# A change to a kernel

A Trainium2 kernel in raw Bass. Each change is traced through the code before it is run; then its result is given, and at the end why.

## The inputs

From the reference program:

~~~python
kernel_name = 'mk_decoder_preln_d2_seqx_r8_6d664f'
~~~

The reference program's inputs, by name, type and shape:

~~~text
x: float32 [2, 512, 128]
ctx_768: float32 [2, 77, 96]
L0_attn_cons_vec: float32 [16]
L0_attn_Wq: float32 [128, 128]
L0_attn_bq: float32 [128]
L0_attn_Wk: float32 [128, 128]
L0_attn_bk: float32 [128]
L0_attn_Wv: float32 [128, 128]
L0_attn_bv: float32 [128]
L0_attn_cg_W: float32 [128, 16]
L0_attn_cg_b: float32 [16]
L0_attn_am_W: float32 [16, 16]
L0_attn_am_b: float32 [16]
L0_attn_ca_Win: float32 [128, 384]
L0_attn_ca_bin: float32 [384]
L0_attn_ca_Wout: float32 [128, 128]
L0_attn_ca_bout: float32 [128]
L0_attn_mc_Win: float32 [128, 384]
L0_attn_mc_bin: float32 [384]
L0_attn_mc_Wout: float32 [128, 128]
L0_attn_mc_bout: float32 [128]
L0_attn_Wo: float32 [128, 128]
L0_attn_bo: float32 [128]
L0_xattn_Wq: float32 [128, 128]
L0_xattn_bq: float32 [128]
L0_xattn_Wk: float32 [96, 128]
L0_xattn_bk: float32 [128]
L0_xattn_Wv: float32 [96, 128]
L0_xattn_bv: float32 [128]
L0_xattn_Wo: float32 [128, 128]
L0_xattn_bo: float32 [128]
L0_ffn_centroids: float32 [8, 128]
L0_ffn_routing_bias: float32 [8]
L0_ffn_Wfc_r: float32 [8, 512, 128]
L0_ffn_Wproj_r: float32 [8, 128, 512]
L0_ffn_Wfc_sh: float32 [2, 512, 128]
L0_ffn_Wproj_sh: float32 [2, 128, 512]
L1_attn_qkv_w: float32 [384, 128]
L1_attn_qkv_b: float32 [384]
L1_attn_proj_w: float32 [128, 128]
L1_attn_proj_b: float32 [128]
L1_xattn_Wq: float32 [128, 128]
L1_xattn_bq: float32 [128]
L1_xattn_Wk: float32 [96, 128]
L1_xattn_bk: float32 [128]
L1_xattn_Wv: float32 [96, 128]
L1_xattn_bv: float32 [128]
L1_xattn_W1: float32 [128, 256]
L1_xattn_b1: float32 [256]
L1_xattn_W2: float32 [256, 128]
L1_xattn_b2: float32 [128]
L1_ffn_Wg: float32 [16, 128]
L1_ffn_W1: float32 [16, 128, 128]
L1_ffn_W2: float32 [16, 64, 128]
L1_ffn_Ws1: float32 [128, 256]
L1_ffn_Ws2: float32 [128, 128]
~~~

## The kernel

This version passes the check below. Parts that the changes do not touch are left out, as marked.

~~~python
from contextlib import ExitStack
import numpy as np
import concourse.bass as bass
from concourse import mybir
F32 = mybir.dt.float32
BF16 = mybir.dt.bfloat16
F32R = mybir.dt.float32r
ALU = mybir.AluOpType
ACT = mybir.ActivationFunctionType
AX = mybir.AxisListType
P = 128
D = 128
NB, S = 2, 512
NT = NB * S // P
TPB = S // P
HALF = 512
CTX_LEN, CTX_D = 77, 96
# ... lines 18 to 23 left out
class Sems:
    def __init__(self, nc, ctx):
        self.nc, self.ctx, self.made = nc, ctx, {}
    def __call__(self, name):
# ... lines 28 to 38 stand in the diff
    def __call__(self, ins):
        self.n += 1
        ins.then_inc(self.sem, 1)
        self.eng.wait_ge(self.sem, self.n)
class LayerNorm:
    def __init__(self, K, tag, banks=(0, 1)):
        self.K, self.tag, self.banks = K, tag, banks
# ... lines 46 to 54 left out
        K, nc = self.K, self.K.nc
        nc.scalar.activation(K.warm[:, :], K.eps[:, :], ACT.Sqrt)
    def stats(self, dve, b):
        K, nc = self.K, self.K.nc
# ... lines 59 to 64 left out
        K, nc = self.K, self.K.nc
# ... lines 66 to 73 left out
        K, nc = self.K, self.K.nc
# ... lines 75 to 81 left out
        K, nc = self.K, self.K.nc
# ... lines 83 to 87 left out
        K, nc = self.K, self.K.nc
# ... lines 89 to 96 left out
        K, nc = self.K, self.K.nc
# ... lines 98 to 112 left out
    def __init__(self, q, k, v, rows, heads, hd, b, key_tiles, q0, k0, out, scale, width, mparts, after=()):
# ... lines 114 to 116 left out
        self.after = after
# ... lines 118 to 133 left out
        row, h0 = self.rows + part, self.heads[0]
# ... lines 135 to 173 left out
        row = 32 * (self.first + j)
        return self.q[row:row + 32, self.strip, t0:t0 + n]
    def k_at(self, j, t0, n, more):
        row = 32 * (self.first + j)
        return self.k[row:row + 32, self.strip, t0:t0 + n]
    def max_rows(self, part):
        row = 32 * self.first + 8 * (3 - self.strip) + part
        return self.by_tile(self.q[row:row + 32 * (self.G - 1) + 1:32, self.strip, self.q0:self.q0 + S])
class Attention:
# ... lines 183 to 188 left out
    def __init__(self, K, tag, jobs, lead, lead_blocks, probs, osb, negmax, prologue=(), extras=None, held=(), evacuate_on_vector=False,
                 busy=(0, 0, 7), within=0):
        self.evacuate_on_vector, self.within = evacuate_on_vector, within
        self.K, self.jobs, self.lead, self.lead_blocks = K, jobs, lead, lead_blocks
# ... lines 193 to 243 left out
    def _schedule(self, extras, held):
        order, jobs = self.order, self.jobs
        todo, late = list(self.group_end), []
# ... lines 247 to 310 left out
        before = self.free_at[step][0]
# ... lines 312 to 323 left out
    def tensor(self, pe):
        K, nc, ps = self.K, self.K.nc, self.K.ps
        for step in self.order:
# ... lines 327 to 334 left out
            if kind == "A":
# ... lines 336 to 342 left out
                for half in range(2):
                    bank = self.bank_of[step] + half
                    q0 = job.q0 + tiles[half % len(tiles)] * P
                    for at, size, rows, keys in job.products(heads[half], q0):
                        last = nc.tensor.matmul(ps[:, bank, at:at + size], rows, keys, start=True, stop=True,
                                                skip_group_check=True)
# ... lines 349 to 392 left out
    def vector(self, dve):
        nc, ps = self.K.nc, self.K.ps
        turned = 0
        for step in self.order:
# ... lines 397 to 401 left out
            if kind == "A":
# ... lines 403 to 414 left out
                nc.vector.tensor_reduce(
                    maxima, scores,
                    AX.X, ALU.max, negate=True).then_inc(self.a_max_done, 1)
# ... lines 418 to 445 left out
        nc, ps = self.K.nc, self.K.ps
# ... lines 447 to 492 left out
class Stacks:
    def __init__(self, K, tag, items, slots, bufs, bank):
        self.K, self.items, self.slots, self.bank = K, items, slots, bank
# ... lines 496 to 504 left out
        self.v_done = K.sem(f"{tag}_v_done")
# ... lines 506 to 508 left out
        return sum(bool(test(it)) for it in self.items[:n + 1])
# ... lines 510 to 512 left out
        it = self.items[n]
# ... lines 514 to 526 left out
        it, slot = self.items[n], self._m(n) % self.slots
# ... lines 528 to 536 left out
        K, nc, it = self.K, self.K.nc, self.items[n]
# ... lines 538 to 546 left out
    def act_first(self, act, n):
        K, nc, it = self.K, self.K.nc, self.items[n]
# ... lines 549 to 551 left out
        product = K.ps[:, self.bank(n), 0:cols]
        if it["kind"] == "gate":
# ... lines 554 to 557 left out
            nc.scalar.activation(K.gate[:, 0:cols], product, ACT.Sigmoid, bias=it["bias"]).then_inc(self.gate_done, 1)
# ... lines 559 to 566 left out
        nc.scalar.activation(full, product, ACT.Identity, bias=it["bias"]).then_inc(self.f_by_act, 1)
        nc.scalar.activation(self._part(n, 0), product, ACT.Identity, bias=it["bias"]).then_inc(self.part1_done, 1)
    def act_second(self, act, n):
        nc, it = self.K.nc, self.items[n]
# ... lines 571 to 574 left out
    def dve_read(self, dve, n):
        K, nc, it = self.K, self.K.nc, self.items[n]
        bank = self.bank(n)
        if it["kind"] == "v":
# ... lines 579 to 584 left out
            last.then_inc(self.v_done, 1)
# ... lines 586 to 614 left out
        it = self.items[n]
# ... lines 616 to 620 left out
        places, row, hd, count = [], 0, it["hd"], it["parts"]
# ... lines 622 to 628 left out
        it = self.items[n]
# ... lines 630 to 651 left out
def interleaved(nc, out, w, moving, sides):
    size = P // sides
    for s in range(sides):
        last = nc.tensor.matmul(out[s * size:(s + 1) * size], w[:, s::sides], moving, start=True, stop=True,
                                skip_group_check=True)
# ... lines 657 to 659 left out
class Region:
    SIZE = 49152
    def __init__(self, sb):
        self.sb, self.users = sb, 0
    def tiles(self, user, *tiles):
        with ExitStack() as own:
            made = [self.sb(f"{user}_{i}", list(shape), dt, own) for i, (shape, dt) in enumerate(tiles)]
        return made
    def keep(self):
# ... lines 669 to 673 left out
def three_passes(nc, out, weights, moving, start, stop):
    for i, (a, b) in enumerate(PASSES):
        last = nc.tensor.matmul(out, weights(a), moving(b), start=(start and i == 0), stop=(stop and i == 2),
                                skip_group_check=True)
# ... lines 678 to 685 left out
def keep_busy(K, bank, count):
    for _ in range(count):
        K.nc.tensor.matmul(K.ps[:, bank, 3 * P:4 * P], K.squares[:, 0, :], K.squares[:, 1, :], start=True, stop=True,
                           skip_group_check=True)
def turn_tiles(nc, pe, K, src, bank0, ready, sem, first=0, count=NT):
# ... lines 691 to 705 left out
def decoder_kernel(nc, A, out):
    ctx = ExitStack()
    with ctx:
        K = Kernel()
        K.nc = nc
        K.sem = Sems(nc, ctx)
        def sb(name, shape, dt=F32, where=ctx):
            return where.enter_context(nc.sbuf_tensor(name, shape, dt))
        K.ps = ctx.enter_context(nc.psum_tensor("ps", [P, 8, 512], F32))
        K.x_tok = sb("x_tok", [P, NT, D])
        K.h_ft = sb("h_ft", [P, NB * S])
        K.xn = sb("xn", [P, NT, D])
        K.stats = sb("stats", [P, NT, 6])
        K.mv = sb("mv", [P, NT, 2])
        K.std = sb("std", [P, 2, NT])
        K.eps = sb("eps", [P, 1])
        K.warm = sb("warm", [P, 1])
        K.ident = sb("ident", [P, P])
        K.inv = sb("inv", [P, 64])
        K.by_strip = sb("columns_by_strip", [P, len(COLUMNS)])
        K.gate = sb("gate", [P, HALF])
        y_ft = sb("y_ft", [CTX_D, NB * CTX_LEN])
        tok_a = sb("tok_a", [P, NT, D])
        ft_a = sb("ft_a", [P, NB * S])
        W, col, row = {}, {}, {}
# ... lines 731 to 735 left out
        K.squares = squares_sb
# ... lines 737 to 752 left out
        x_loaded, w_loaded, ffn0_loaded, rest_loaded = (K.sem(n) for n in (
            "x_loaded", "w_loaded", "ffn0_loaded", "rest_loaded"))
# ... lines 755 to 758 left out
        quant_tiles = region.tiles(
# ... lines 760 to 762 left out
        cross_tiles = region.tiles("crossing", ([P, 2, NB * S], F32), ([P, NB * S], F32R), ([P, NB * S], F32R))
        silu_tiles = region.tiles("silu", ([P, 2, NB * S], F32), ([P, 6, 512], F32), ([P, 9, 2, 256], F32R),
# ... lines 765 to 770 stand in the diff
                      (W["L0_ffn_centroids"], "L0_ffn_centroids"), (W["L1_ffn_Wg"], "L1_ffn_Wg"),
# ... lines 772 to 777 stand in the diff
        ws2 = sb("ws2", [P, D])
        xw1 = sb("xw1", [D, 256])
        xw2 = sb("xw2", [P, 2, D])
        keep = ("ffn0_loaded", "rest_loaded", "f1_stored")
        Q = QuantTiles(K, sb)
        X = CrossTiles(K, sb, W, row, y_ft)
# ... lines 784 to 792 stand in the diff
            cross_attention_heads(K, sb, st, W, X, tok_a, nc, cross_tiles[1:], tail)
        with ExitStack() as st:
            experts_silu(K, sb, st, W, w2, ws2, out, nc, Q, hid, tail)
CAUSAL_W = 0.7
META_W = (0.9 - 0.8) / 0.2 * 0.3
class GatedAttention(Attention):
    lead_growth = 4
    FILL_BANK = 6
    def __init__(self, K, stk, stk_prologue, bufs, jobs, lead, prologue, extras, held, W, col, row, wide):
        self.wide = wide
        self.own_bank = {wide.TURN: 4, wide.Q: 5, wide.SCORES: 7}
        self.stk, self.stk_prologue, self.W, self.col, self.row = stk, stk_prologue, W, col, row
        self.tok_a, self.tok_b, self.ft_a, self.c_ft = bufs[3:]
# ... lines 806 to 834 left out
        K, nc, ps, bank = self.K, self.K.nc, self.K.ps, self.bank_of.get(step)
# ... lines 836 to 891 left out
    def extra_vector(self, dve, step):
        K, nc = self.K, self.K.nc
# ... lines 894 to 903 left out
        product = K.ps[:, self.bank_of[step], :]
# ... lines 905 to 937 left out
def gated_attention(K, sb, st, A, W, col, row, packed, tok_a, ft_a, w_ident, x_loaded, w_loaded, gated_tiles, wide, wfc, wproj,
# ... lines 939 to 954 left out
    def q_or_k(kind, w, b, stack, hd, parts, h=None, **more):
        weights, bias = W["L0_attn_" + w][:, :], "L0_attn_" + w.replace("W", "b")
        items.append(dict(kind=kind, w=weights, sides=PAIR_SIDES if parts == 3 else 1,
                          bias=(col_at if parts == 3 else col)[bias], h=h or K.h_ft, t0=b * S, cols=S, s0=0,
# ... lines 959 to 1022 left out
    last_gated = max(u for u, j in enumerate(jobs) if j.out is tok_a)
    extras["after", ("E", last_gated, 0)] = [("F", last_gated, 0), ("F", last_gated, 1)]
    X = WideCross
# ... lines 1026 to 1038 left out
    bufs = (*attention_buffers(sb, "0", st), tok_a, tok_b, ft_a, c_ft)
# ... lines 1040 to 1049 left out
    att.late_loaded = (late_loaded, 16 * (len(packed) - 3))
    squares = packed[0][0]
# ... lines 1052 to 1058 stand in the diff
            sp.dma_start(squares[:, 0:FIRST_SQUARES, :], A["squares"][:, 0:FIRST_SQUARES, :]).then_inc(w_loaded, 16)
            for tile, name in packed[1:4]:
                src = A[name] if tile.shape[0] == A[name].shape[0] else A[name].broadcast_to(list(tile.shape))
                sp.dma_start(whole(tile), src).then_inc(w_loaded, 16)
            sp.dma_start(squares[:, FIRST_SQUARES:, :], A["squares"][:, FIRST_SQUARES:, :]).then_inc(late_loaded, 16)
            for tile, name in packed[4:]:
                src = A[name] if tile.shape[0] == A[name].shape[0] else A[name].broadcast_to(list(tile.shape))
                sp.dma_start(whole(tile), src).then_inc(late_loaded, 16)
            att.sync(sp)
        @block.scalar
# ... lines 1069 to 1078 left out
        @block.gpsimd
        def _(pool):
            made = Chain(pool, w_ident)
            made(nc.gpsimd.memset(K.eps[:, :], EPS))
            made(nc.gpsimd.memset(K.ident[:, :], 0.0))
            made(nc.gpsimd.affine_select(out=K.ident[:, :], in_=K.ident[:, :], compare_op=ALU.not_equal, fill=1.0,
                                         base=0, pattern=[[-1, P]], channel_multiplier=1))
            fill_stack(nc.gpsimd, k16, 1).then_inc(made_k, 1)
            filled = Chain(pool, made_v)
# ... lines 1088 to 1094 left out
        @block.tensor
# ... lines 1096 to 1106 left out
        @block.vector
        def _(dve):
# ... lines 1109 to 1115 left out
            summed = Chain(dve, gate_sum)
# ... lines 1117 to 1120 left out
            dve.wait_ge(ln.turned, NT)
            nc.vector.tensor_copy(K.h_ft[:, HALF:2 * HALF], K.ps[:, ln.banks[1], :]).then_inc(ln.h_by_dve, 1)
# ... lines 1123 to 1129 stand in the diff
        @block.scalar
        def _(act):
            att.scalar(act)
        @block.tensor
        def _(pe):
            att.tensor(pe)
        @block.vector
        def _(dve):
            att.vector(dve)
def add_product(nc, dve, K, bank0, bias_row, done, added):
    for b in range(NB):
        tiles = K.x_tok[:, b * TPB:(b + 1) * TPB, :]
        nc.vector.tensor_tensor(tiles, tiles, bias_row.unsqueeze(1).broadcast_to([P, TPB, D]),
# ... lines 1143 to 1149 left out
class WideCross:
    NORM, TURN, Q, SCORES, PROBS, VALUES, OUT, STATS2, TURN2, LOW, KV = range(11)
    SCALE = 16.0 ** -0.5
    def __init__(self, K, sb, W, col, row, y_ft, tok_a, ft_a, h2):
        self.K, self.W, self.col, self.row, self.y_ft = K, W, col, row, y_ft
        self.tok_a, self.ft_a, self.h2 = tok_a, ft_a, h2
# ... lines 1156 to 1159 left out
        self.n = {x: K.sem("x0_" + x) for x in (
            "kv_done", "k_out", "v_out", "q_done", "q_out", "s_done", "max_done", "shifted", "exp_done", "sum_done",
# ... lines 1162 to 1174 left out
    def tensor(self, pe, b, i, bank):
        K, nc, n, W = self.K, self.K.nc, self.n, self.W
# ... lines 1177 to 1187 left out
        elif i == self.Q:
            pe.wait_ge(self.ln.h_ready, b + 1)
            nc.tensor.matmul(K.ps[:, bank, :], W["L0_xattn_Wq"][:, :], K.h_ft[:, half], start=True, stop=True) \
                .then_inc(n["q_done"], 1)
        elif i == self.SCORES:
            pe.wait_ge(n["k_out"], 1)
            pe.wait_ge(n["q_out"], b + 1)
            for t in tiles:
                last = nc.tensor.matmul(K.ps[:, bank, t * keys:(t + 1) * keys], self.q(b)[:, t * P:(t + 1) * P],
                                        self.k[:, b * keys:(b + 1) * keys], start=True, stop=True,
                                        skip_group_check=True)
# ... lines 1199 to 1219 left out
    def scalar(self, act, b, i, bank):
        K, nc, n = self.K, self.K.nc, self.n
        half = slice(b * S, (b + 1) * S)
        if i == self.KV:
            act.wait_ge(n["kv_done"], 1)
            nc.scalar.activation(self.k[:, :], K.ps[:, bank, 0:NB * CTX_LEN], ACT.Identity,
                                 bias=self.col["L0_xattn_bk"]).then_inc(n["k_out"], 1)
# ... lines 1227 to 1230 left out
        elif i == self.Q:
            act.wait_ge(n["q_done"], b + 1)
# ... lines 1233 to 1240 left out
        elif i == self.VALUES:
            act.wait_ge(n["o_done"], b + 1)
            nc.scalar.copy(self.ft_a[:, half], K.ps[:, bank, :]).then_inc(n["o_out"], 1)
# ... lines 1244 to 1248 left out
    def vector(self, dve, b, i, bank):
        K, nc, n, red = self.K, self.K.nc, self.n, self.red
# ... lines 1251 to 1261 left out
        elif i == self.SCORES:
            scores = K.ps[:, bank, 0:TPB * CTX_LEN].rearrange("p (t k) -> p t k", k=CTX_LEN)
            dve.wait_ge(n["s_done"], b + 1)
            nc.vector.tensor_reduce(red[:, 0, t], scores, AX.X, ALU.max).then_inc(n["max_done"], 1)
# ... lines 1266 to 1269 left out
        elif i == self.PROBS:
            dve.wait_ge(n["exp_done"], b + 1)
            nc.vector.tensor_reduce(red[:, 1, t], self.probs(b), AX.X, ALU.add).then_inc(n["sum_done"], 1)
# ... lines 1273 to 1297 left out
def top2(nc, dve, K, sb, st, tag, E, keys):
    chain = Chain(dve, K.sem(tag + "_top2"))
# ... lines 1300 to 1322 left out
class QuantTiles:
    BANK = (2, 4, 6)
# ... lines 1325 to 1327 left out
        self.bias = sb("qkv_bias", [1, 3, D])
        self.ones_row = sb("ones_row", [1, 512])
# ... lines 1330 to 1343 left out
        chain(ops.affine_select(out=live, in_=live, compare_op=ALU.is_ge, fill=0.0, base=0,
                                pattern=[[-32, 4], [-8, 4]], channel_multiplier=1))
        chain(ops.affine_select(out=live, in_=live, compare_op=ALU.is_ge, fill=0.0, base=7,
                                pattern=[[32, 4], [8, 4]], channel_multiplier=-1))
        chain(ops.affine_select(out=ones, in_=ones, compare_op=ALU.is_ge, fill=0.0, base=-24,
                                pattern=[[-32, 4], [8, 4]], channel_multiplier=1))
        chain(ops.affine_select(out=ones, in_=ones, compare_op=ALU.is_ge, fill=0.0, base=25,
                                pattern=[[32, 4], [-8, 4]], channel_multiplier=-1))
# ... lines 1352 to 1358 left out
        for which in range(2):
# ... lines 1360 to 1369 left out
class CrossTiles:
    def __init__(self, K, sb, W, row, y_ft):
        keys = NB * CTX_LEN
        self.K, self.W, self.row, self.y_ft = K, W, row, y_ft
# ... lines 1374 to 1378 left out
        self.n = {x: K.sem("kx_" + x) for x in ("made", "projected", "full", "first", "second", "v_out", "stacked")}
    def bias(self, name):
# ... lines 1381 to 1384 left out
        ops, chain = self.K.nc.gpsimd, Chain(pool, self.n["made"])
# ... lines 1386 to 1391 left out
    def project(self, pe, bank):
        K, nc, keys = self.K, self.K.nc, NB * CTX_LEN
        interleaved(nc, K.ps[:, bank, 0:keys], self.W["L1_xattn_Wk"], self.y_ft[:, :], STRIP_SIDES) \
            .then_inc(self.n["projected"], 1)
        for b in range(NB):
            nc.tensor.matmul(K.ps[0:CTX_LEN, bank, 256 + b * D:256 + (b + 1) * D],
                             self.y_ft[:, b * CTX_LEN:(b + 1) * CTX_LEN], self.W["L1_xattn_Wv"][:, :], start=True,
                             stop=True, skip_group_check=True).then_inc(self.n["projected"], 1)
    def first_parts(self, act, bank):
        K, nc = self.K, self.K.nc
        act.wait_ge(self.n["projected"], 3)
        product, bias = K.ps[:, bank, 0:NB * CTX_LEN], self.bias("L1_xattn_bk")
        nc.scalar.activation(self.full[:, :], product, ACT.Identity, bias=bias).then_inc(self.n["full"], 1)
        nc.scalar.activation(self.parts[:, HIGH, :], product, ACT.Identity, bias=bias).then_inc(self.n["first"], 1)
# ... lines 1406 to 1410 left out
    def values(self, dve, bank):
        K, nc = self.K, self.K.nc
        dve.wait_ge(self.n["made"], self.MADE)
        dve.wait_ge(self.n["first"], 1)
        bias = self.row["L1_xattn_bv"][0:CTX_LEN, :].rearrange("p (h d) -> p h d", d=8)
        for b in range(NB):
            product = K.ps[0:CTX_LEN, bank, 256 + b * D:256 + (b + 1) * D]
            nc.vector.tensor_tensor(self.v[0:CTX_LEN, b, 0, :, 0:8], product.rearrange("p (h d) -> p h d", d=8), bias,
                                    ALU.add).then_inc(self.n["v_out"], 1)
    def load(self, sp):
        n, loads = self.n, 0
        sp.wait_ge(n["made"], 5)
        for c, (_, part) in enumerate(PASSES):
            sp.wait_ge(n[("first", "second")[part]], 1)
            for j in range(4):
                for b in range(NB):
                    sp.dma_start(as_f32(self.k[32 * j + c:32 * j + 32:4, :, j, b * CTX_PAD:b * CTX_PAD + CTX_LEN]),
                                 as_f32(self.parts[32 * j:32 * j + 32, part, b * CTX_LEN:(b + 1) * CTX_LEN])) \
                        .then_inc(n["stacked"], 16)
                    loads += 1
        sp.wait_ge(n["stacked"], 16 * loads)
def experts_gelu(K, sb, st, W, A, routing_b, wfc, wproj, h2, ffn0_loaded, nc, Q, X, weights, columns_sb, wide, ft_a, col,
                 row, late, rest_loaded):
    E, NS, FT = 8, 2, 4
    SLOTS, LAG, WS = 6, 3, 3
    hid = sb("hid", [P, SLOTS, 512], F32, st)
    wfc2 = sb("wfc2", [P, WS, 2, 512], F32R, st)
    comb = sb("comb", [P, NT, E], F32, st)
# ... lines 1439 to 1449 left out
    run, chain, number = top2(nc, nc.vector, K, sb, st, "f0", E, keys[:, :, :])
# ... lines 1451 to 1462 left out
    BIAS_AT = 48
    CROSS_AT = 56
    NEXT_STD_AT, NEXT_AT = 46, M - 8
    meta = slice(S, 2 * S)
    mixed = K.xn[:, TPB:NT, :].rearrange("p t d -> p (t d)")
    def y_bank(g):
        return g % 2
    def tiles_of(b):
        return slice(b * TPB, (b + 1) * TPB)
    def cut_high(act, k):
        if k >= WS:
            act.wait_ge(n["fc_done"], FT * (k - WS + 1))
        nc.scalar.copy(wfc2[:, k % WS, HIGH, :], wfc[:, work[k][0], :]).then_inc(n["w_high"], 1)
    def cut_low(dve, k):
# ... lines 1477 to 1483 stand in the diff
                for i in range(b * TPB, (b + 1) * TPB):
                    nc.tensor.matmul(K.ps[:, 7, i * E:(i + 1) * E], K.h_ft[:, i * P:(i + 1) * P],
                                     W["L0_ffn_centroids"][:, :], start=True, stop=True,
                                     skip_group_check=True).then_inc(n["raw_done"], 1)
# ... lines 1488 to 1499 left out
            def proj(m):
# ... lines 1501 to 1505 left out
                for i in range(TPB):
                    last = nc.tensor.matmul(K.ps[:, y_bank(g), i * P:(i + 1) * P], hid[:, m % SLOTS, i * P:(i + 1) * P],
                                            wproj[:, FT * e + f, :], start=(f == 0 and i == 0), stop=(f == FT - 1),
                                            skip_group_check=True)
                last.then_inc(n["hid_used"], 1)
            raw_scores(0)
            nc.tensor.matmul(K.ps[:, 6, :], W["L0_attn_mc_Wout"][:, :], ft_a[:, meta], start=True, stop=True) \
                .then_inc(n["meta_done"], 1)
            for m in range(M + LAG):
                if m < M:
                    fc(m)
                if m == 2:
                    pe.wait_ge(n["attended"], 1)
                    for t in range(TPB):
                        last = nc.tensor.matmul(K.ps[:, MIX_BANK, t * P:(t + 1) * P],
                                                ft_a[:, S + t * P:S + (t + 1) * P], W["L0_attn_Wo"][:, :], start=True,
# ... lines 1522 to 1557 left out
        def _(act):
# ... lines 1559 to 1570 left out
            for m in range(M):
# ... lines 1572 to 1590 left out
                if m == BIAS_AT + 1:
# ... lines 1592 to 1595 left out
                    nc.scalar.copy(Q.bias[:, 2, :], K.ps[0:1, 6, 2 * P:3 * P]).then_inc(n["bias_out"], 1)
# ... lines 1597 to 1620 left out
        def _(sp):
            for tile, name in zip(late, ("L1_ffn_W1", "L1_ffn_W2", "L1_ffn_Ws1", "L1_ffn_Ws2", "L1_xattn_W1",
                                         "L1_xattn_W2")):
                sp.dma_start(tile[:, :] if len(tile.shape) == 2 else tile[:, :, :], A[name]).then_inc(rest_loaded, 16)
            X.load(sp)
        @block.vector
        def _(dve):
# ... lines 1628 to 1661 left out
            def x_ends(b):
                dve.wait_ge(next_ln.h_ready, b + 1)
                half = K.h_ft[:, b * S:(b + 1) * S]
                nc.vector.tensor_reduce(Q.ends[:, 0, b:b + 1], half, AX.X, ALU.min, negate=True).then_inc(n["ends"], 1)
                nc.vector.tensor_reduce(Q.ends[:, 1, b:b + 1], half, AX.X, ALU.max).then_inc(n["ends"], 1)
# ... lines 1667 to 1750 left out
    def column(self, which, a=0):
        return self.tile[:, which, a:a + 1]
    def reduce(self, chain, src, a=0):
        chain(self.nc.vector.tensor_reduce(self.column(self.NEG_MIN, a), src, AX.X, ALU.min, negate=True))
        return self.nc.vector.tensor_reduce(self.column(self.MAX, a), src, AX.X, ALU.max)
    def follow(self, chain, ends=None):
# ... lines 1757 to 1762 left out
        chain(vec.scalar_tensor_tensor(out=low, in0=neg_min, scalar=-1.0, in1=inv, op0=ALU.mult, op1=ALU.mult))
# ... lines 1764 to 1778 left out
    def rounded(self, chain, dst, src, a=0):
# ... lines 1780 to 1787 left out
        self.K = K
# ... lines 1789 to 1799 left out
class Spread:
    def __init__(self, K, tag, bank, w, tops, ones):
        self.K, self.bank, self.n, self.tops, self.ones = K, bank, 2 * w, tops, ones
# ... lines 1803 to 1806 left out
    def tensor(self, pe, ends):
        K, nc, n = self.K, self.K.nc, self.n
# ... lines 1809 to 1811 left out
        nc.tensor.matmul(K.ps[:, self.bank, P:P + n], self.ones[0:n, :], self.tops[0:n, 1:1 + n], start=True,
                         stop=True, skip_group_check=True).then_inc(self.spread, 1)
    def vector(self, dve, chain):
        K, nc, n = self.K, self.K.nc, self.n
        dve.wait_ge(self.turned, 1)
        chain(nc.vector.tensor_reduce(self.tops[0:n, 0:1], K.ps[0:n, self.bank, 0:P], AX.X, ALU.max))
        nc.vector.tensor_scalar(self.tops[0:n, 1:1 + n], K.ident[0:n, 0:n], self.tops[0:n, 0:1], None, ALU.mult) \
# ... lines 1819 to 1825 stand in the diff
    qkv_range = Ranges(nc, sb("qkv_range", [P, 6, 3], F32, st), 3)
# ... lines 1827 to 1832 stand in the diff
                                       "v_ints", "v_ready", "first_strip", "strips", "score_scale", "o_scaled",
                                       "o_ints", "o_turned", "o_out0", "o_out1", "bias_added", "y_done", "added")}
    spread_qkv = Spread(K, "q1_qkv", 0, 3, tops, Q.ones)
    spread_out = Spread(K, "q1_out", 0, 1, tops, Q.ones)
    BANK = Q.BANK
# ... lines 1838 to 1840 left out
    for b in range(NB):
        for g in range(4):
            for first, count in [(0, 2), (2, 2)] if g == b == 0 else [(0, 4)]:
                jobs.append(StripJob(q, k, Q.v, g, b, tok_a, score_scale, mparts, first, count))
# ... lines 1845 to 1847 left out
    jobs[0].after_b = [(n["k_first"], 1), (n["k_scaled"], 1), (n["v_scaled"], 2)]
    for b in range(NB):
# ... lines 1850 to 1865 stand in the diff
                    pe.wait_ge(n["x_quant"], b + 1)
                    nc.tensor.matmul(K.ps[:, BANK[a] + b, :], w_high[:, a, :], xq[:, half(b)], start=False, stop=False,
                                     skip_group_check=True)
# ... lines 1869 to 1874 stand in the diff
                    tokens = slice(b * S + i * P, b * S + (i + 1) * P)
                    last = nc.tensor.matmul(K.ps[:, BANK[2] + b, i * P:(i + 1) * P], as_f32(xq[:, tokens]), w_v[:, :],
                                            start=False, stop=True, skip_group_check=True)
                last.then_inc(n["v_done"], 1)
            spread_qkv.tensor(pe, qkv_range.tile[:, 0:2, :].rearrange("p e a -> p (e a)"))
# ... lines 1880 to 1882 left out
            for i in range(NT):
                pe.wait_ge(n["o_ints"], i // TPB + 1)
                nc.tensor.matmul(K.ps[:, 4 + i // TPB, P * (i % TPB):P * (i % TPB) + P], o_ints[:, i, :],
                                 Q.ident[:, :], start=True, stop=True, skip_group_check=True) \
                    .then_inc(n["o_turned"], 1)
            for i in range(NT):
# ... lines 1889 to 1891 left out
                nc.tensor.matmul(K.ps[:, 2 + i // TPB, P * (i % TPB):P * (i % TPB) + P], ft_a[:, i * P:(i + 1) * P],
                                 Q.wT[:, 3, :], start=True, stop=True, skip_group_check=True).then_inc(n["y_done"], 1)
        @block.scalar
        def _(act):
# ... lines 1896 to 1900 left out
            for a, b in ((0, 0), (0, 1), (1, 1), (2, 0), (2, 1)):
                nc.scalar.activation(t[:, a, half(b)], K.ps[:, BANK[a] + b, :], ACT.Identity, bias=Q.round[:, :],
                                     scale=qkv_range.column(Ranges.INV, a)) \
# ... lines 1904 to 1906 left out
            att.scalar(act)
            act.wait_ge(n["o_turned"], TPB)
# ... lines 1909 to 1915 stand in the diff
            chain(x_range.follow_ints(chain))
            nc.vector.engine_nop().then_inc(n["x_scale"], 1)
# ... lines 1918 to 1920 left out
            nc.vector.scalar_tensor_tensor(out=w_low[:, :, :], in0=Q.wT[:, 0:2, :], scalar=x_range.column(Ranges.SCALE),
                                           in1=as_f32(w_high[:, :, :]), op0=ALU.mult, op1=ALU.subtract) \
# ... lines 1923 to 1930 stand in the diff
            last.then_inc(spread_qkv.reduced, 1)
            ends = spread_qkv.vector(dve, chain).rearrange("p (e a) -> p e a", e=2)
            chain(nc.vector.tensor_scalar(qkv_range.tile[:, 0:2, :], ends, 0.0, None, ALU.max))
            qkv_range.follow_ints(chain).then_inc(n["ranges"], 1)
            dve.wait_ge(n["ranges"], 1)
            qkv_range.scaled(nc.vector, t[:, 1, half(0)], K.ps[:, BANK[1], :], 1).then_inc(n["k_first"], 1)
            dve.wait_ge(n["k_first"], 1)
            qkv_range.ints(nc.vector, ints[:, 1, half(0)], t[:, 1, half(0)], 1).then_inc(n["k_ints0"], 1)
            dve.wait_ge(n["q_scaled"], 1)
            qkv_range.ints(nc.vector, ints[:, 0, half(0)], t[:, 0, half(0)], 0).then_inc(n["q_ints0"], 1)
# ... lines 1941 to 1944 left out
            nc.vector.tensor_scalar(score_scale[:, :], qkv_range.column(Ranges.SCALE, 0),
                                    qkv_range.column(Ranges.SCALE, 1), 8.0 ** -0.5, ALU.mult, ALU.mult) \
# ... lines 1947 to 1949 left out
            flat = tok_a[:, :, :].rearrange("p t d -> p (t d)")
            out_range.reduce(chain, flat).then_inc(spread_out.reduced, 1)
            for b in range(NB):
                tiles = K.x_tok[:, b * TPB:(b + 1) * TPB, :]
                nc.vector.tensor_tensor(tiles, tiles, row["L1_attn_proj_b"].unsqueeze(1).broadcast_to([P, TPB, D]),
# ... lines 1955 to 1958 left out
            for b in range(NB):
                tiles = tok_a[:, b * TPB:(b + 1) * TPB, :]
                out_range.scaled(nc.vector, tiles, tiles).then_inc(n["o_scaled"], 1)
            for b in range(NB):
                tiles = slice(b * TPB, (b + 1) * TPB)
                dve.wait_ge(n["o_scaled"], b + 1)
                out_range.ints(nc.vector, o_ints[:, tiles, :], tok_a[:, tiles, :]).then_inc(n["o_ints"], 1)
            dve.wait_ge(n["o_turned"], NT)
            nc.vector.tensor_copy(ft_a[:, half(1)], K.ps[:, 5, :]).then_inc(n["o_out1"], 1)
# ... lines 1968 to 1975 left out
        def _(pool):
            def values(b):
                pool.wait_ge(n["v_scaled"], b + 1)
                tile = t[:, 2, half(b)]
                qkv_range.ints(nc.gpsimd, tile, tile, 2).then_inc(n["v_ints"], 1)
                pool.wait_ge(n["v_ints"], b + 1)
                nc.gpsimd.tensor_scalar(Q.v[:, b, :, :, 0:8], tile.rearrange("p (t h d) -> p t h d", t=TPB, d=8),
                                        qkv_range.column(Ranges.SCALE, 2), None, ALU.mult).then_inc(n["v_ready"], 1)
# ... lines 1984 to 1991 left out
            for a, scaled, done in ((0, (n["q_scaled"], 2), n["q_ints1"]), (1, (n["k_scaled"], 1), n["k_ints1"])):
                pool.wait_ge(*scaled)
                qkv_range.ints(nc.gpsimd, ints[:, a, half(1)], t[:, a, half(1)], a).then_inc(done, 1)
# ... lines 1995 to 2003 left out
class HeadsTail:
    TURN, UP_A, UP_B, DOWN, STATS, TURN_H, LOW = range(7)
    def __init__(self, K, col, row, tok_a, ft_a, xw1, xw2, relu, h2, up2, raw_up, rest_loaded):
        self.K, self.col, self.row, self.tok_a, self.ft_a = K, col, row, tok_a, ft_a
        self.xw1, self.xw2, self.relu, self.h2, self.up2, self.raw_up = xw1, xw2, relu, h2, up2, raw_up
        self.rest_loaded = rest_loaded
# ... lines 2010 to 2017 left out
    def up_weights(self, k):
        w1, ws1 = self.raw_up
        return ws1[:, :] if k == 0 else w1[:, 2 * (k - 1):2 * k, :].rearrange("p f d -> p (f d)")
    def split_high(self, act, k):
        if k == 0:
            act.wait_ge(self.rest_loaded, 16 * 6)
# ... lines 2024 to 2028 left out
    def tensor(self, pe, b, i, bank):
        K, nc, n = self.K, self.K.nc, self.n
# ... lines 2031 to 2036 left out
        elif i in (self.UP_A, self.UP_B):
            f = i - self.UP_A
            if f == 0:
                pe.wait_ge(self.rest_loaded, 16 * 6)
# ... lines 2041 to 2053 left out
    def scalar(self, act, b, i, bank):
        K, nc, n = self.K, self.K.nc, self.n
        half = slice(b * S, (b + 1) * S)
        if i == self.TURN:
            act.wait_ge(n["o_turned"], b + 1)
            nc.scalar.copy(self.ft_a[:, half], K.ps[:, bank, :]).then_inc(n["o_out"], 1)
        elif i in (self.UP_A, self.UP_B):
            f = i - self.UP_A
            act.wait_ge(n["up_done"], 2 * b + f + 1)
            nc.scalar.activation(self.relu[:, f, half], K.ps[:, bank, :], ACT.Relu,
                                 bias=self.col[("L1_xattn_b1a", "L1_xattn_b1b")[f]]).then_inc(n["up_out"], 1)
# ... lines 2065 to 2070 left out
        K, nc, n = self.K, self.K.nc, self.n
# ... lines 2072 to 2115 left out
def cross_attention_heads(K, sb, st, W, X, tok_a, nc, tiles_of_region, tail):
    NK = CTX_LEN
    ln = LayerNorm(K, "ln4")
    q_high, q_low = tiles_of_region
    mparts = sb("mparts_x", [TPB * 4, 5, 2, P], F32R, st)
    s = {k: [K.sem(f"x1_{k}{b}") for b in range(NB)] for k in ("projected", "high", "low", "stacked")}
    bias = X.bias("L1_xattn_bq")
    jobs = [CrossJob(X.q, X.k, X.v, 32, list(range(g, g + 4)), 8, b, [(0, NK)], b * S, b * CTX_PAD, tok_a, 8.0 ** -0.5,
# ... lines 2124 to 2133 left out
    def low_part(dve, b):
        dve.wait_ge(s["high"][b], 1)
        nc.vector.scalar_tensor_tensor(out=q_low[:, half(b)], in0=K.ps[:, 4 + b, :], scalar=bias,
                                       in1=as_f32(q_high[:, half(b)]), op0=ALU.add, op1=ALU.subtract) \
            .then_inc(s["low"][b], 1)
    def load(eng, b, which):
        for c in which:
            part = PASSES[c][0]
# ... lines 2142 to 2148 stand in the diff
            load(sp, 1, (0, 1, 2))
            att.sync(sp)
        @block.tensor
# ... lines 2152 to 2159 left out
        @block.scalar
        def _(act):
            ln.scalar(act)
            for b in range(NB):
                act.wait_ge(s["projected"][b], 1)
                nc.scalar.activation(q_high[:, half(b)], K.ps[:, 4 + b, :], ACT.Identity, bias=bias) \
# ... lines 2166 to 2172 left out
        @block.vector
# ... lines 2174 to 2178 left out
def experts_silu(K, sb, st, W, w2, ws2, out, nc, Q, hid, tail):
# ... lines 2180 to 2191 left out
    n = {k: K.sem("f1_" + k) for k in ("raw_done", "shifted", "exp_done", "comb_ready", "comb_turned", "comb_out",
                                       "made", "padded", "ug_done", "silu_done", "prod_done", "spread", "weighted",
# ... lines 2194 to 2197 left out
    run, chain, number = top2(nc, nc.vector, K, sb, st, "f1", E, tmp[:, :, :])
# ... lines 2199 to 2210 left out
        return m - b - 1 if k else None
    def spread_bank(m):
# ... lines 2213 to 2219 stand in the diff
                for i in range(b * TPB, (b + 1) * TPB):
                    nc.tensor.matmul(K.ps[:, RAW_BANK[b], i * E:(i + 1) * E], K.h_ft[:, i * P:(i + 1) * P],
                                     W["L1_ffn_Wg"][:, :], start=True, stop=True,
                                     skip_group_check=True).then_inc(n["raw_done"], 1)
# ... lines 2224 to 2235 left out
            def turn_combine(b):
                pe.wait_ge(n["made"], 4)
                pe.wait_ge(n["comb_ready"], b + 1)
                for i in range(TPB):
                    nc.tensor.matmul(K.ps[0:PARTS, COMB_BANK[b], P * i:P * i + P], parts[:, b * TPB + i, :],
                                     Q.ident[:, :], start=True, stop=True, skip_group_check=True) \
# ... lines 2242 to 2249 left out
            def down(m):
# ... lines 2251 to 2257 left out
                for i in range(TPB):
                    last = nc.tensor.matmul(K.ps[:, ACC[b], i * P:(i + 1) * P], hid[:, m % SLOTS, i * P:(i + 1) * P],
                                            raw_down(k), start=(k == 0 and i == 0), stop=(k == NP_),
                                            skip_group_check=True)
# ... lines 2262 to 2302 left out
        def _(pool):
            number(nc.gpsimd)
            made = Chain(pool, n["made"])
# ... lines 2306 to 2319 left out
        def _(dve):
            def product(m):
# ... lines 2322 to 2399 left out
def _layout(np, I):
# ... lines 2401 to 2451 left out
    w1 = I["L1_ffn_W1"].reshape(8, 2, D, 2, 64)
# ... lines 2453 to 2478 left out
~~~

## The check

Each version is built for the chip and then run in the instruction-level simulator with its race detector on. The run must end, and the outputs must be finite and agree with the reference within bounds. A version can fail by a data race, a semaphore race, a deadlock, NaN or inf, wrong values, a read of memory that it has not written, or a refusal by the build. The simulator fills memory that was never written with NaN and refuses most reads of bytes that still belong to an earlier tile.

## Change 1, to the kernel above

~~~diff
--- before.py
+++ after.py
@@ -28,11 +28,9 @@
         if name not in self.made:
             self.made[name] = self.nc.alloc_semaphore(name=name)
         return self.made[name]
-    def recycle(self, keep=()):
+    def release(self, keep):
         done = [n for n in self.made if n not in keep]
-        self.nc.all_engine_barrier()
         self.nc.clear_and_free_semaphores([self.made.pop(n) for n in done])
-        self.nc.all_engine_barrier()
 class Chain:
     def __init__(self, eng, sem):
         self.eng, self.sem, self.n = eng, sem, 0
@@ -765,6 +763,7 @@
                                   ([P, 2, NB * S], F32R))[1:]
         region.keep()
         wide = WideCross(K, sb, W, col, row, y_ft, tok_a, ft_a, h2)
+        lasting = set(K.sem.made)
         with ExitStack() as st:
             packed = [(squares_sb, "squares"), (columns_sb, "columns"), (rows_sb, "rows"), (modulation, "modulation"),
                       (context_sb, "context_weights"), (y_ft, "ctx_768"), (routing_b, "L0_ffn_routing_bias"),
@@ -772,6 +771,7 @@
                       (qkv_w, "L1_attn_qkv_w"), (proj_w, "L1_attn_proj_w")]
             gated_attention(K, sb, st, A, W, col, row, packed, tok_a, ft_a, w_ident, x_loaded, w_loaded, gated_tiles, wide,
                             wfc, wproj, ffn0_loaded)
+        K.sem.release(lasting)
         w1 = sb("w1", [D, 16, 128])
         w2 = sb("w2", [P, 8, D])
         ws1 = sb("ws1", [D, 256])
@@ -784,9 +784,9 @@
         with ExitStack() as st:
             experts_gelu(K, sb, st, W, A, routing_b, wfc, wproj, h2, ffn0_loaded, nc, Q, X, weights, columns_sb, wide, ft_a, col, row,
                          (w1, w2, ws1, ws2, xw1, xw2), rest_loaded)
-        K.sem.recycle(keep)
+        experts_sems = set(K.sem.made) - set(keep)
         with ExitStack() as st:
-            quantised_attention(K, sb, st, row, Q, tok_a, ft_a, nc, quant_tiles)
+            quantised_attention(K, sb, st, row, Q, tok_a, ft_a, nc, quant_tiles, experts_sems)
         hid, up2, h2_last = silu_tiles
         tail = HeadsTail(K, col, row, tok_a, ft_a, xw1, xw2, cross_tiles[0], h2_last, up2, (w1, ws1), rest_loaded)
         with ExitStack() as st:
@@ -1052,7 +1052,7 @@
     x_tiles = A["x"].rearrange("b (t p) d -> p (b t) d", p=P)
     def whole(tile):
         return tile[:, :] if len(tile.shape) == 2 else tile[:, :, :]
-    with nc.Block() as block:
+    with nc.Block(no_gpsimd_drain=True) as block:
         @block.sync
         def _(sp):
             sp.dma_start(K.x_tok[:, 0:TPB, :], x_tiles[:, 0:TPB, :]).then_inc(x_loaded, 16)
@@ -1123,7 +1123,7 @@
             dve.wait_ge(made_v, 5)
             att.vector(dve)
 def attention_block(nc, att):
-    with nc.Block() as block:
+    with nc.Block(no_gpsimd_drain=True) as block:
         @block.sync
         def _(sp):
             att.sync(sp)
@@ -1477,7 +1477,7 @@
         dve.wait_ge(n["w_high"], k + 1)
         nc.vector.tensor_tensor(wfc2[:, k % WS, LOW, :], wfc[:, work[k][0], :], as_f32(wfc2[:, k % WS, HIGH, :]),
                                 ALU.subtract).then_inc(n["w_low"], 1)
-    with nc.Block() as block:
+    with nc.Block(no_gpsimd_drain=True) as block:
         @block.tensor
         def _(pe):
             def raw_scores(b):
@@ -1819,7 +1819,7 @@
             .then_inc(self.diagonal, 1)
         dve.wait_ge(self.spread, 1)
         return K.ps[:, self.bank, P:P + n]
-def quantised_attention(K, sb, st, row, Q, tok_a, ft_a, nc, tiles_of_region):
+def quantised_attention(K, sb, st, row, Q, tok_a, ft_a, nc, tiles_of_region, done_sems):
     T = NB * S
     q, k, t, ints, x_scaled, xq, w_high, w_low, w_v, o_ints = tiles_of_region
     x_range = Ranges(nc, sb("x_range", [P, 6, 1], F32, st), 1)
@@ -1827,6 +1827,7 @@
     out_range = Ranges(nc, sb("out_range", [P, 6, 1], F32, st), 1)
     tops = sb("tops", [6, 7], F32, st)
     score_scale = sb("score_scale", [P, 1], F32, st)
+    q_ends = sb("q_ends", [P, 2, NB], F32, st)
     mparts = sb("mparts_q", [TPB * 4, 3, 2, P], BF16, st)
     n = {x: K.sem("q1_" + x) for x in ("x_scale", "x_quant", "w_high", "w_low", "w_v", "q_done", "k_done", "v_done",
                                        "reduced", "ranges", "q_scaled", "k_scaled", "v_scaled", "k_first", "q_ints0", "k_ints0", "q_ints1", "k_ints1",
@@ -1850,16 +1851,14 @@
         jobs[5 * b].after_v = [(n["v_ready"], b + 1)]
     att = QuantAttention(K, "attq", jobs, 2, 8, *attention_buffers(sb, "q", st), evacuate_on_vector=True,
                          busy=(0, 0, 1))
+    chain_sem = K.sem("q1_chain")
+    K.sem.release(set(K.sem.made) - done_sems)
     def strip_of(ops, which, g, b):
         return ops.tensor_scalar((q, k)[which][:, g, half(b)], ints[:, which, half(b)], Q.low(which, g),
                                  Q.high(which, g), ALU.max, ALU.min)
-    with nc.Block() as block:
+    with nc.Block(no_gpsimd_drain=True) as block:
         @block.tensor
         def _(pe):
-            for b in range(NB):
-                nc.tensor.matmul(K.ps[:, BANK[2] + b, :], Q.ones_row[0:1, 0:P],
-                                 Q.bias[0:1, 2, :].unsqueeze(1).broadcast_to([1, TPB, D]), start=True, stop=False,
-                                 skip_group_check=True)
             pe.wait_ge(n["w_high"], 1)
             for a in range(2):
                 for b in range(NB):
@@ -1869,6 +1868,10 @@
                     pe.wait_ge(n["w_low"], 1)
                     nc.tensor.matmul(K.ps[:, BANK[a] + b, :], w_low[:, a, :], xq[:, half(b)], start=False, stop=True,
                                      skip_group_check=True).then_inc((n["q_done"], n["k_done"])[a], 1)
+            for b in range(NB):
+                nc.tensor.matmul(K.ps[:, BANK[2] + b, :], Q.ones_row[0:1, 0:P],
+                                 Q.bias[0:1, 2, :].unsqueeze(1).broadcast_to([1, TPB, D]), start=True, stop=False,
+                                 skip_group_check=True)
             pe.wait_ge(n["w_v"], 1)
             for b in range(NB):
                 for i in range(TPB):
@@ -1909,7 +1912,7 @@
             nc.scalar.copy(ft_a[:, half(0)], K.ps[:, 4, :]).then_inc(n["o_out0"], 1)
         @block.vector
         def _(dve):
-            chain = Chain(dve, K.sem("q1_chain"))
+            chain = Chain(dve, chain_sem)
             ends = x_range.tile[:, 0:2, 0]
             chain(nc.vector.scalar_tensor_tensor(out=ends, in0=Q.ends[:, :, 0], scalar=0.0, in1=Q.ends[:, :, 1],
                                                  op0=ALU.max, op1=ALU.max))
@@ -1923,8 +1926,14 @@
                 .then_inc(n["w_low"], 1)
             chain(x_range.scaled(nc.vector, x_scaled[:, half(1)], K.h_ft[:, half(1)]))
             x_range.ints(nc.vector, xq[:, half(1)], x_scaled[:, half(1)]).then_inc(n["x_quant"], 1)
-            for a in range(3):
-                dve.wait_ge((n["q_done"], n["k_done"], n["v_done"])[a], 2)
+            for b in range(NB):
+                dve.wait_ge(n["q_done"], b + 1)
+                product = K.ps[:, BANK[0] + b, :]
+                chain(nc.vector.tensor_reduce(q_ends[:, 0, b:b + 1], product, AX.X, ALU.min, negate=True))
+                chain(nc.vector.tensor_reduce(q_ends[:, 1, b:b + 1], product, AX.X, ALU.max))
+            chain(nc.vector.tensor_reduce(qkv_range.tile[:, 0:2, 0], q_ends[:, :, :], AX.X, ALU.max))
+            for a in range(1, 3):
+                dve.wait_ge((n["k_done"], n["v_done"])[a - 1], 2)
                 last = qkv_range.reduce(chain, K.ps[:, BANK[a]:BANK[a] + 2, :].rearrange("p b t -> p (b t)"), a)
                 if a < 2:
                     chain(last)
@@ -2142,7 +2151,7 @@
             eng.wait_ge(s[("high", "low")[part]][b], 1)
             eng.dma_start(as_f32(X.q[c::4, :, half(b)]), as_f32((q_high, q_low)[part][:, half(b)])) \
                 .then_inc(s["stacked"][b], 16)
-    with nc.Block() as block:
+    with nc.Block(no_gpsimd_drain=True) as block:
         @block.sync
         def _(sp):
             load(sp, 0, (0, 2))
@@ -2213,7 +2222,7 @@
         return 6 + weighed(m) % 2
     def raw_down(k):
         return ws2[:, :] if k == 0 else w2[:, k - 1, :]
-    with nc.Block() as block:
+    with nc.Block(no_gpsimd_drain=True) as block:
         @block.tensor
         def _(pe):
             def raw(b):
~~~

### Trace

1. The hunks, in the diff's order.
 - `Sems.recycle` becomes `release`, and both `all_engine_barrier()` calls go.
 - `lasting` records the names made before gated attention.
 - `K.sem.release(lasting)` is added after gated attention.
 - `recycle(keep)` becomes the name set `experts_sems`, passed to the quantised phase.
 - Six `nc.Block()` calls gain `no_gpsimd_drain=True`.
 - A tile `q_ends [P, 2, NB]` F32 is added.
 - `chain_sem` is requested early, and the done semaphores are released before the quantised block.
 - Two V-bias matmuls (banks 6 and 7) move behind the q and k matmuls.
 - The q range is reduced per batch half from banks 2 and 3, then combined.

2. V-bias move. `BANK = (2, 4, 6)`, so the moved matmuls write `K.ps[:, 6 + b, :]`, banks 6 and 7, with `start=True`. The q and k products use banks 2, 3 and 4, 5. The V products come after with `start=False`, and TensorE matmuls start and complete in program order, as the Trainium skill's page on TensorE says. For b=0 the bias sets bank 6 whole (4 × 128 = 512 columns), and four products of 128 columns then add onto it. For b=1 the same holds in bank 7. The first writer of each bank is still the `start=True` one. `Q.bias` was copied in the experts block and `ones_row` is not touched here. No wait sat on the moved lines, so none is lost. Closed by `start=True, stop=False` standing ahead of the V loop.

3. Per-half q reduction. `dve.wait_ge(n["q_done"], b + 1)` asks for 1, then 2. The low matmul carries `.then_inc((n["q_done"], n["k_done"])[a], 1)` once per trip. At b=0 DVE reads bank 2 after the first increment; at b=1 it reads bank 3 after the second. Could DVE meet a TensorE write in the same bank? While DVE reads bank 2, the later writes go to banks 3 to 7, or to bank 2 not at all, since q's low matmul is its last (`stop=True`). The exact loop header of the low matmuls is among lines left out; the index `BANK[a] + b` and the old wait for 2 fit one increment per half.

4. Values of the q range. `q_ends[:, 0, b]` holds the negated minimum, `q_ends[:, 1, b]` the maximum. The final reduce takes `[P, 2, 2]` over X by max into `qkv_range.tile[:, 0:2, 0]`, a `[P, 2]` target. The maximum of the negated minima is the negated global minimum. The block later reads `qkv_range.tile[:, 0:2, :]` as ends, so rows 0 and 1 are the wanted ones, column 0 being q. The input has one PSUM tensor per instruction, and the writes are to SBUF. Every reduce goes through `chain`, whose `wait_ge(self.sem, self.n)` orders the `q_ends` writes before their read; a same-engine read after write on VectorE needs a wait or an explicit drain, since the Trainium skill's VectorE page says the per-op DRAIN does not make it safe.

5. The shortened loop `for a in range(1, 3)`. At a=1 it picks `[0]`, that is `k_done`; at a=2 it picks `[1]`, `v_done`, with 2 each. `if a < 2: chain(last)` still chains k, and the last of V goes to `spread_qkv.reduced`. Column 0 has been chained on DVE before that increment. Holds.

6. Space. `q_ends` takes 2 × 2 × 4 = 16 bytes of payload per partition; growth is small.

7. Second release. `experts_sems = set(K.sem.made) - set(keep)` is taken before the quantised phase makes any name. `K.sem.release(set(K.sem.made) - done_sems)` keeps everything else, so `done` is exactly those older names. All q1 names, the `Attention` names and `chain_sem` are requested beforehand, so the numbers being cleared are not in use in the coming block by any printed request. The next owners come in the cross phase, after the quantised block. This ordering avoids the need for a barrier behind the clear, provided block ends join the engines; the engines are unsynchronised otherwise.

8. Does the number of semaphores overflow? The q1 names now coexist with the experts' names, and the gated names are freed first to compensate. The full count cannot be formed because many `K.sem` lines are left out.

9. First release. `K.sem.release(lasting)` clears the names made inside `gated_attention`. Is a kept name wrongly cleared? `x_loaded`, `w_loaded`, `ffn0_loaded`, `rest_loaded` and the `x0_` names of `WideCross` are made before `lasting`, so they stay. `keep` names are included.

10. What follows the first clear? The next code is `sb(...)`, `QuantTiles(K, sb)`, `CrossTiles(K, sb, W, row, y_ft)` which makes seven `kx_` names, then `experts_gelu` with its own names, then its `nc.Block`. These requests come after the free, unlike in step 7, so the freed numbers are open to them. The clear is an instruction on some engine; the removed second `all_engine_barrier()` was what held the other engines behind it.

11. Run the start of the experts block. PE enters `raw_scores(0)` and does `.then_inc(n["raw_done"], 1)` four times for b=0. ACT runs `cut_high(0)`, which has no wait when `k < WS`, beyond left-out lines, and increments `w_high`; DVE waits `w_high >= 1`. Nothing printed makes any of these wait for the engine that clears. If `raw_done` or `w_high` carries a freed number, its increment and the clear are unordered: the clear may wipe a count or a wait may be met by the old one. The entry of a block and the allocator's order of reuse are not printed, so the collision is likely rather than certain.

12. Is the clear itself late enough? Ahead of it stands the end of the gated block, whose joining of engines is presumed; with `no_gpsimd_drain=True` the pool's outstanding work matters. Pool's `Chain` waits on each increment, and DVE waits `made_v` for 5, so the gated pool work printed is consumed. In the experts block X's `made` is awaited by `sp.wait_ge(n["made"], 5)` and by `dve.wait_ge(n["made"], self.MADE)`. The drain flag alone shows no failure.

13. Weighing. The arithmetic, banks and waits of the q and V changes hold. The second release requests its successors' names first; the first release does the reverse, with both barriers gone, and the experts' phase opens at once on semaphores that may be the just-freed ones. The forecast is a semaphore race between the clear after gated attention and the first increments or waits of the experts block, with a pass left open if freed numbers are handed out last.

Verdict before the run: it fails with a semaphore race (chance of passing: 40 in 100).

### Result

The version failed with a semaphore race.

~~~text
SemaphoreRace: PE (I-2938) increments semaphore 151:f0_raw_done from 0 to 1 but is not ordered after Pool (I-2934), which cleared it: on hardware the increment may land before that and be discarded.
~~~

## Trying a fix

Steps 10 and 11 found it: 151:f0_raw_done is `n["raw_done"]` of the experts block, incremented by PE (I-2938), and Pool (I-2934) is the clear from `K.sem.release(lasting)`. The repair here orders all engines behind that clear; a barrier there also covers semaphores requested on left-out lines.

~~~diff
--- before.py
+++ after.py
@@ -773,4 +773,5 @@
                             wfc, wproj, ffn0_loaded)
         K.sem.release(lasting)
+        nc.all_engine_barrier()
         w1 = sb("w1", [D, 16, 128])
         w2 = sb("w2", [P, 8, D])
~~~

Every engine now meets Pool after its clear and before the experts block, so every reused number is ordered, not 151 alone. The second release stays without a barrier: its printed requests precede it, and the cross phase requests after the quantised block ends. No semaphore or byte of SBUF is added by name. What remains is a request inside the quantised block on a left-out line, or a later fault that this one hid. Chance of passing: 85 in 100.

The patched version passed the check.

The run confirms that a barrier behind the first clear is enough for the check; it was not run on a chip. The patch cures the fault by real order. The barrier stands behind a clear that change 1 added; the two barriers that change 1 removed stood around the clear after `experts_gelu`, and neither is put back there. The second release needed no mending. The other hunks passed only together, and none was tested alone.

## Why change 1 failed

The rule comes from the message: an increment that is meant to land after a clear of its semaphore must be ordered after that clear, or it may land before and be discarded. In the passing kernel `recycle(keep)` put a barrier on each side of its clear, and no clear stood between `gated_attention` and `experts_gelu`.

A run on a chip could be harmed: the message says the increment may be discarded, and the Trainium skill's architecture page says engines synchronise only through semaphores.

The trace in hindsight. The forecast of the trace was right. Steps 10 and 11 decided it: "the freed numbers are open to them", with `raw_done` named. The message settles step 11's doubt about the allocator: the number was indeed handed out again.

Step 4's "one PSUM tensor per instruction" is false for the final reduce, which reads `q_ends` in SBUF. Step 9's "`keep` names are included" is not shown for `f1_stored`. Step 10 is false in saying that the removed second `all_engine_barrier()` held the other engines behind this clear: it stood behind the clear after `experts_gelu`, and the clear after `gated_attention` is new and never had a barrier.

Step 3 is false in saying that the loop header of the low matmuls is left out: `for a in range(2):` and `for b in range(NB):` are printed in the diff, and the lines from there to the low matmul are all printed, so one increment per half is shown. Step 8's count and step 11's `cut_high(0)` call rest on left-out lines; step 12 presumes the block's join. Step 7's second release stands unchanged in the patched version.

To carry over. When a semaphore clear is added, or a barrier around one is removed, check whether names requested after the clear can take the freed numbers, and whether every engine that first increments them is ordered after the clearing engine.
